# A change to a kernel

A Trainium2 kernel in raw Bass. Each change is traced through the code before it is run; then its result is given, and at the end why.

## The inputs

From the reference program:

~~~python
kernel_name = 'mk_xattn_seq_d1_seqx_r2_a89edc'
_drawn_inputs = setup_inputs
def setup_inputs(seed: int=0):
    np.random.seed(seed)
    _w = jnp.asarray
    def _rec_inputs():
        import jax
        import jax.numpy as jnp
        _rk = jax.random.key(seed)
        x = -0.0003929 + 0.9999 * jax.random.normal(jax.random.fold_in(_rk, 1), (16, 512, 512), jnp.float32)
        _lenS = 512 - jax.random.randint(jax.random.fold_in(_rk, 7), (16,), 0, max(1, 512 // 4) + 1, jnp.int32)
        _lenS2 = 512 - jax.random.randint(jax.random.fold_in(_rk, 8), (16,), 0, max(1, 512 // 4) + 1, jnp.int32)
        _ctx_1024P = jax.random.normal(jax.random.fold_in(_rk, 11), (16, 16, 512), jnp.float32)
        _ctx_1024c = jax.random.dirichlet(jax.random.fold_in(_rk, 511), 0.3 * jnp.ones((16,), jnp.float32), (16, 512))
        _ctx_1024t = jnp.einsum('bsk,bkd->bsd', _ctx_1024c, _ctx_1024P)
        _ctx_1024t = _ctx_1024t * jax.lax.rsqrt(jnp.mean(jnp.square(_ctx_1024t)) + 1e-12) * 0.953939
        ctx_1024 = 0.000227908 + 0.99994 * (_ctx_1024t + 0.3 * jax.random.normal(jax.random.fold_in(_rk, 611), (16, 512, 512), jnp.float32))
        itok_BxS_0_255 = jax.random.randint(jax.random.fold_in(_rk, 12), (16, 512), 0, 128, jnp.int32)
        return (x, ctx_1024, itok_BxS_0_255)
    x, ctx_1024, itok_BxS_0_255 = _rec_inputs()
    def _L0_xattn_setup():
        import jax, jax.numpy as jnp
        import numpy as np
        import math
        EPS_RMS = 1.1920929e-07
        EPS_DEN = 1e-06
        def rmsnorm(x, gamma):
            ms = jnp.mean(x * x, axis=-1, keepdims=True)
            return x * jax.lax.rsqrt(ms + EPS_RMS) * gamma
        key = jax.random.key(seed)
        ks = jax.random.split(key, 8)
        B, T, K, D = (4, 2048, 128, 512)
        x_tokens = jax.random.normal(ks[0], (B, T, D), dtype=jnp.float32)
        ctx = jax.random.normal(ks[1], (B, K, D), dtype=jnp.float32)
        idx = jnp.sort(jax.random.randint(ks[2], (B, T), 0, K), axis=-1)
        s = 1.0 / math.sqrt(D)
        Wq = jax.random.normal(ks[3], (D, D), dtype=jnp.float32) * s
        Wk = jax.random.normal(ks[4], (D, D), dtype=jnp.float32) * s
        Wv = jax.random.normal(ks[5], (D, D), dtype=jnp.float32) * s
        Wo = jax.random.normal(ks[6], (D, D), dtype=jnp.float32) * s
        return {'x_tokens': x_tokens, 'ctx': ctx, 'ctx_index_per_token': idx, 'gamma_q': jnp.ones((D,), jnp.float32), 'gamma_kv': jnp.ones((D,), jnp.float32), 'Wq': Wq, 'Wk': Wk, 'Wv': Wv, 'Wo': Wo}
    _L0_xattn_all = _L0_xattn_setup()
    _L0_xattn_in = {k: v for k, v in _L0_xattn_all.items() if k in ('gamma_q', 'gamma_kv', 'Wq', 'Wk', 'Wv', 'Wo')}
    del _L0_xattn_all
    return {'x': x, 'ctx_1024': ctx_1024, 'itok_BxS_0_255': itok_BxS_0_255, 'L0_xattn_gamma_q': _L0_xattn_in['gamma_q'], 'L0_xattn_gamma_kv': _L0_xattn_in['gamma_kv'], 'L0_xattn_Wq': _L0_xattn_in['Wq'], 'L0_xattn_Wk': _L0_xattn_in['Wk'], 'L0_xattn_Wv': _L0_xattn_in['Wv'], 'L0_xattn_Wo': _L0_xattn_in['Wo']}
def setup_inputs(seed=0):
    import zlib
    import numpy as np
    out = dict(_drawn_inputs(seed))
    spreads = {'L0_xattn_gamma_q': (1.0, 0.2), 'L0_xattn_gamma_kv': (1.0, 0.2)}
    factors = {}
    for name, (base, spread) in spreads.items():
        noise = np.random.default_rng([zlib.crc32(name.encode()), seed]).standard_normal(out[name].shape)
        drawn = base * np.exp(spread * noise) if base else spread * noise
        out[name] = jnp.asarray(drawn.astype(out[name].dtype))
    for name, factor in factors.items():
        out[name] = (out[name] * factor).astype(out[name].dtype)
    return out
~~~

## The kernel

This version passes the check below. Parts that the changes do not touch are left out, as marked.

~~~python
from contextlib import ExitStack
import concourse.bass as bass
from concourse import mybir
F32 = mybir.dt.float32
F32R = mybir.dt.float32r
BF16 = mybir.dt.bfloat16
I32 = mybir.dt.int32
ALU = mybir.AluOpType
ACT = mybir.ActivationFunctionType
AX = mybir.AxisListType
EPS_RMS = 1.1920929e-07
EPS_DEN = 1e-06
B, S, D, NK, NH = 16, 512, 512, 512, 16
P = 128
HD = D // NH
C = D // P
G = C
KT = NK // P
KF = P + 2
GUARD = EPS_DEN * HD
WQ, WK, WV, WO = range(4)
HI, LO = 0, 1
TERMS = ((HI, HI), (LO, HI), (HI, LO))
def xattn_program(nc, xT, cT, c128T, idx, gq, gkv, wqT, wkT, wvT, woT, outT):
# ... lines 25 to 28 left out
    with ExitStack() as ctx:
        def sb(name, shape, dt=F32, where=ctx):
            return where.enter_context(nc.sbuf_tensor(name, shape, dt))
# ... lines 32 to 36 left out
        ones = sb("ones", [P, P])
# ... lines 38 to 67 left out
        x_in = sb("x_in", [P, 2, S])
        x_hi = sb("x_hi", [P, C, S], F32R)
        x_lo = sb("x_lo", [P, C, S], F32R)
        x_sq = sb("x_sq", [P, S])
# ... lines 72 to 84 stand in the diff
        v128 = sb("v128", [P, G, B])
        weights = stage[:].rearrange("p a (b v) s -> p (a b) v s", v=2)
# ... lines 87 to 93 stand in the diff
        r = sb("r", [P, 2, S])
        on_hi_n = sb("on_hi_n", [P, C, S], F32R)
        on_lo_n = sb("on_lo_n", [P, C, S], F32R)
        res = sb("res", [P, 2, S])
        ps = ctx.enter_context(nc.psum_tensor("ps", [P, 8, 512], F32))
        w_part = (w_hi, w_lo)
# ... lines 100 to 113 left out
        x_loaded, res_loaded, stored, keys_moved = (two(n) for n in
                                                    ("x_loaded", "res_loaded", "stored", "keys_moved"))
        ctx_loaded, idx_loaded_n = one("ctx_loaded idx_loaded_n")
        s_done, av_done, last_key_done, q_done, k_done, v_done, o_done, ss_done, guard_done, v128_done = one(
            "s_done av_done last_key_done q_done k_done v_done o_done ss_done guard_done v128_done")
        m_ready, e1_ready, o_ready, acc_ready, den_step, r_ready, guard_ready, last_key_built = one(
            "m_ready e1_ready o_ready acc_ready den_step r_ready guard_ready last_key_built")
        rms_step, mask_step, k_lo_ready, q_lo_ready, out_ready, v128_ready = one(
            "rms_step mask_step k_lo_ready q_lo_ready out_ready v128_ready")
        w_ready, x_hi_ready, x_sq_ready, csq_ready, root_ready, kn_hi_ready, k_hi_ready = one(
            "w_ready x_hi_ready x_sq_ready csq_ready root_ready kn_hi_ready k_hi_ready")
        q_hi_ready, v_ready, on_hi_ready = one("q_hi_ready v_ready on_hi_ready")
        settled_count, x_lo_ready, x_sum_step, e_ready, on_ready, on_lo_ready, zeroed = one(
            "settled_count x_lo_ready x_sum_step e_ready on_ready on_lo_ready zeroed")
        CHUNK_TERMS = [(c, pw, pm) for c in range(C) for pw, pm in TERMS]
        def project(out, w, g, moving_hi, moving_lo):
            moving = (moving_hi, moving_lo)
            for n, (c, part_w, part_m) in enumerate(CHUNK_TERMS):
# ... lines 132 to 147 stand in the diff
            sp.wait_ge(k_lo_ready, c * 2 + half + 1)
            settled(sp)
            for u in range(2):
                for quad in range(4):
                    j = 2 * u + quad % 2
                    sp.dma_start(
                        keys[HD * quad:HD * (quad + 1), :].rearrange("p (g j) l k -> p g j l k", j=4)
                        [:, 2 * half:2 * half + 2, j].bitcast(F32),
# ... lines 156 to 238 stand in the diff
            if not (isinstance(b, int) and b == 0 and s == 0):
                pe.wait_ge(m_ready, b * 8 + 2 * s + u - 1)
            if u == 0:
                pe.wait_ge(q_lo_ready, b * 4 + s + 1)
                pe.wait_ge(keys_moved[s // 2], b * 128 + 128)
            for v in range(2):
                for part in (HI, LO):
                    last = nc.tensor.matmul(ps[:, 2 * u + v], keys[:, 4 * s + 2 * u + v, part, 0:P],
                                            queries[:, 2 * s + u], start=part == HI, stop=part == LO)
            last.then_inc(s_done, 1)
        def sums(pe, b, g):
            if not (isinstance(b, int) and b == 0 and g == 0):
                pe.wait_ge(o_ready, b * 4 + g)
            if g == 0:
                pe.wait_ge(v_ready, b + 1)
                if not (isinstance(b, int) and b == 0):
                    pe.wait_ge(den_step, b * 3 - 2)
            pe.wait_ge(w_ready, b * 8 + 2 * g + 2)
            for j in range(4):
                h = 4 * g + j
                nc.tensor.matmul(ps[HD * j:HD * (j + 1), AV], values[:, HD * h:HD * (h + 1)],
                                 weights[:, (2 * g + j // 2) % 4, j % 2], start=True, stop=True)
            for j in range(4):
                last = nc.tensor.matmul(ps[HD * j:HD * (j + 1), DEN], den_rows[:, g],
                                        weights[:, (2 * g + j // 2) % 4, j % 2],
                                        start=g == 0, stop=g == G - 1)
            last.then_inc(av_done, 1)
        def last_key_scores(pe, b, s):
            pe.wait_ge(last_key_built, b * 2 + s // 2 + 1)
# ... lines 268 to 390 stand in the diff
            if u == 0 and s == 0:
                dve.wait_ge(mask_step, b * 4 + 4)
            if not (isinstance(b, int) and b == 0 and s < 2):
                dve.wait_ge(av_done, b * 4 + s - 1)
            nc.vector.scalar_tensor_tensor(
                out=weights[:, (2 * s + u) % 4], in0=ps[:, 2 * u:2 * u + 2], scalar=0.0,
                in1=mask[:, par].unsqueeze(1).broadcast_to([P, 2, S]),
                op0=ALU.max, op1=ALU.mult).then_inc(m_ready, 1)
        def masked_last_key(dve, b, par, s):
            dve.wait_ge(last_key_done, b * 4 + s + 1)
# ... lines 401 to 407 stand in the diff
            dve.wait_ge(e_ready, b * 4 + g + 1)
            first = isinstance(b, int) and b == 0
            if not first:
                dve.wait_ge(on_ready, b * 4 + g - 3)
            nc.vector.scalar_tensor_tensor(
                out=o[:, g], in0=e[:, g % 2], scalar=v128[:, g, bass.ds(b, 1)], in1=ps[:, AV],
                op0=ALU.mult, op1=ALU.add).then_inc(o_ready, 1)
            if g == 0:
                if not first:
                    dve.wait_ge(r_ready, b * 4)
                nc.vector.tensor_scalar(den[:], e[:, g % 2], den_sel[:, HD * g:HD * g + 1], None, ALU.mult)\
                    .then_inc(acc_ready, 1)
            else:
                dve.wait_ge(acc_ready, b * 4 + g)
# ... lines 422 to 432 stand in the diff
            if g == 0:
                dve.wait_ge(den_step, b * 3 + 3)
            if not (isinstance(b, int) and b == 0 and g < 2):
# ... lines 436 to 447 stand in the diff
                dve.wait_ge(last_key_done, c * 4 + 2 * half - 2)
            for u in range(2):
                for part in (HI, LO):
# ... lines 451 to 455 left out
                    last = nc.vector.tensor_copy(dst, src.bitcast(F32))
            last.then_inc(last_key_built, 1)
        def rms_sum(dve, k, n):
            dve.wait_ge(csq_ready, k + 1)
            if not (isinstance(k, int) and k == 0):
# ... lines 461 to 470 stand in the diff
            nc.vector.tensor_tensor(rms_t[:, 0:n], rms_r[:, 0:n], rms_r[:, 0:n], ALU.mult).then_inc(rms_step, 1)
            dve.wait_ge(rms_step, k * 8 + 4)
            nc.vector.scalar_tensor_tensor(out=rms_t[:, 0:n], in0=rms_t[:, 0:n], scalar=-0.5, in1=rms_a[:, 0:n],
                                           op0=ALU.mult, op1=ALU.mult).then_inc(rms_step, 1)
            dve.wait_ge(rms_step, k * 8 + 5)
            nc.vector.scalar_tensor_tensor(out=rms_t[:, 0:n], in0=rms_t[:, 0:n], scalar=1.5, in1=rms_r[:, 0:n],
                                           op0=ALU.add, op1=ALU.mult).then_inc(rms_step, 1)
            dve.wait_ge(rms_step, k * 8 + 6)
# ... lines 479 to 484 stand in the diff
        def keys_low(dve, c, half):
# ... lines 486 to 498 stand in the diff
            dve.wait_ge(idx_loaded_n, c * 16 + 16)
            if not (isinstance(c, int) and c == 0):
# ... lines 501 to 504 left out
            nc.vector.scalar_tensor_tensor(out=out, in0=idx_in[:], scalar=low, in1=out,
                                           op0=ALU.is_ge, op1=ALU.mult).then_inc(mask_step, 1)
        def make_mask_keys(dve, c, par):
# ... lines 508 to 595 stand in the diff
            nc.scalar.activation(w, w, ACT.Square).then_inc(w_ready, 1)
        def x_high(act, c, k):
            act.wait_ge(x_loaded[k % 2], c * 32 + 16 * (k // 2) + 16)
            if k == 0 and not (isinstance(c, int) and c == 0):
                act.wait_ge(q_done, c * 4)
            nc.scalar.activation(x_hi[:, k], x_in[:, k % 2], ACT.Copy).then_inc(x_hi_ready, 1)
        def x_square(act, c, k):
            if k == 0:
                if not (isinstance(c, int) and c == 0):
                    act.wait_ge(guard_done, c)
            elif k > 1:
                act.wait_ge(x_sum_step, c * 3 + k - 1)
            elif not (isinstance(c, int) and c == 0):
                act.wait_ge(x_sum_step, c * 3)
            nc.scalar.activation(x_sum[:] if k == 0 else x_sq[:], x_in[:, k % 2], ACT.Square)\
                .then_inc(x_sq_ready, 1)
        def ctx_square(act, k, n):
# ... lines 613 to 618 stand in the diff
            nc.scalar.activation(rms_y[:, 0:n], rms_a[:, 0:n], ACT.Sqrt).then_inc(root_ready, 1)
        def kn_high(act, k, n):
            act.wait_ge(rms_step, k * 8 + 7)
# ... lines 622 to 626 left out
            nc.scalar.activation(kn_hi[:, :, 0:n], ctx_in[:, :, 0:n], ACT.Copy).then_inc(kn_hi_ready, 1)
        def keys_high(act, c, half):
            act.wait_ge(k_done, c * 2 + half + 1)
# ... lines 630 to 690 stand in the diff
            kn_high(act, 0, B)
            for k in range(C):
                x_high(act, 0, k)
                x_square(act, 0, k)
# ... lines 695 to 706 stand in the diff
        def x_low(pool, c, k):
            pool.wait_ge(x_hi_ready, c * 4 + k + 1)
            nc.gpsimd.tensor_tensor(x_lo[:, k], x_in[:, k % 2], x_hi[:, k].bitcast(F32), ALU.subtract)\
                .then_inc(x_lo_ready, 1)
        def add_square(pool, c, k):
            pool.wait_ge(x_sq_ready, c * 4 + k + 1)
            if k > 1:
                pool.wait_ge(x_sum_step, c * 3 + k - 1)
            nc.gpsimd.tensor_tensor(x_sum[:], x_sum[:], x_sq[:], ALU.add).then_inc(x_sum_step, 1)
        def square_last_key(pool, b, s):
            pool.wait_ge(e1_ready, b * 4 + s + 1)
            nc.gpsimd.tensor_tensor(e[:, s % 2], e[:, s % 2], e[:, s % 2], ALU.mult).then_inc(e_ready, 1)
        def normalize(pool, b, g):
            pool.wait_ge(r_ready, b * 4 + g + 1)
            pool.wait_ge(o_ready, b * 4 + g + 1)
            nc.gpsimd.tensor_tensor(r[:, g % 2], o[:, g], r[:, g % 2], ALU.mult).then_inc(on_ready, 1)
        def output_low(pool, b, g):
# ... lines 724 to 746 stand in the diff
            nc.gpsimd.memset(keys[:].bitcast(F32), 0.0).then_inc(zeroed, 1)
            nc.gpsimd.memset(last_key[:].bitcast(F32), 0.0).then_inc(zeroed, 1)
            for k in range(C):
                x_low(pool, 0, k)
# ... lines 751 to 759 stand in the diff
                     + [f"{n}{t}" for t in range(KT) for n in ("below", "mask")]
                     + [n for g in range(G) for n in [f"m{g}{t}" for t in range(KT)]
                        + [f"den{g}", f"inv{g}", f"on{g}", f"on_lo{g}"]]
# ... lines 763 to 1048 left out
~~~

## The check

Each version is built for the chip and then run in the instruction-level simulator with its race detector on. The run must end, and the outputs must be finite and agree with the reference within bounds. A version can fail by a data race, a semaphore race, a deadlock, NaN or inf, wrong values, a read of memory that it has not written, or a refusal by the build. The simulator fills memory that was never written with NaN and refuses most reads of bytes that still belong to an earlier tile.

## Change 1, to the kernel above

~~~diff
--- before.py
+++ after.py
@@ -72,13 +72,13 @@
         x_sum = sb("x_sum", [P, S])
         queries = sb("queries", [P, 2 * G, S], F32R)
         ctx_in = sb("ctx_in", [P, C, KF])
-        csq = sb("csq", [P, C, KF])
         csum = sb("csum", [P, KF])
         rms_a, rms_r, rms_t = (sb(f"rms_{n}", [P, KF]) for n in "art")
         rms_y = csum
         kn_hi = sb("kn_hi", [P, C, KF], F32R)
         kn_lo = sb("kn_lo", [P, C, KF], F32R)
         k_parts = sb("k_parts", [P, G, 2, KF], F32R)
+        csq = k_parts[:, :, 0].bitcast(F32)
         keys = sb("keys", [P, NH, 2, KF], F32R)
         last_key = sb("last_key", [P, 2 * G, 2, P], F32R)
         values = sb("values", [P, D])
@@ -87,7 +87,7 @@
         idx_in = sb("idx_in", [P, S], I32)
         mask = sb("mask", [P, 2, S], BF16)
         mask_last = sb("mask_last", [P, S], BF16)
-        guard = sb("guard", [P, S])
+        guard = sb("guard", [P, 2, S])
         e = sb("e", [P, 2, S])
         o = sb("o", [P, G, S])
         den = sb("den", [P, S])
@@ -132,16 +132,21 @@
                 last = nc.tensor.matmul(out, w_part[part_w][:, w, c, g * P:(g + 1) * P], moving[part_m][:, c],
                                         start=n == 0, stop=n == len(CHUNK_TERMS) - 1)
             return last
-        BANK = (6, 7)
+        Q_BANK, K_BANK, O_BANK, LAST_KEY_BANK = (6, 7, 6, 6), (6, 7), (6, 7, 6, 7), (6, 6, 7, 7)
+        V_BANK, RMS_BANK, GUARD_BANK, V128_BANK = 7, 7, 6, 6
         AV, DEN = 4, 5
         def batches(eng, step):
-            step(eng, 0, 0, False, True)
-            step(eng, 1, 1, True, True)
+            step(eng, 0, 0)
+            step(eng, 1, 1)
             with eng.Fori(0, (B - 4) // 2) as k:
-                step(eng, k * 2 + 2, 0, True, True)
-                step(eng, k * 2 + 3, 1, True, True)
-            step(eng, B - 2, 0, True, True)
-            step(eng, B - 1, 1, True, False)
+                step(eng, k * 2 + 2, 0)
+                step(eng, k * 2 + 3, 1)
+            step(eng, B - 2, 0)
+            step(eng, B - 1, 1)
+        def has_before(b, n):
+            return not isinstance(b, int) or b - n >= 0
+        def has_after(b, n):
+            return not isinstance(b, int) or b + n < B
         def settled(eng):
             eng.sem_inc(settled_count, 1)
         def move_keys(sp, c, half):
@@ -156,83 +161,90 @@
                         k_parts[HD * j:HD * (j + 1), 2 * half:2 * half + 2].bitcast(F32)).then_inc(keys_moved[half], 16)
         def load_x(sp, c, k):
             sp.dma_start(x_in[:, k % 2], x_dram[bass.ds(c, 1), :, k].squeeze(0)).then_inc(x_loaded[k % 2], 16)
-        def load_ctx_idx(sp, c):
+        def load_ctx(sp, c):
             sp.dma_start(ctx_in[:], c_dram[bass.ds(c, 1), :, :, 0:KF].squeeze(0)).then_inc(ctx_loaded, 16)
+        def load_idx(sp, c):
             sp.dma_start(idx_in[:], idx[bass.ds(c, 1)].partition_broadcast(P).squeeze(1))\
                 .then_inc(idx_loaded_n, 16)
         def load_residual(sp, b, g):
-            if g >= 2:
-                sp.wait_ge(stored[g % 2], b * 32 + 16)
+            if g >= 2 or has_before(b, 1):
+                sp.wait_ge(stored[g % 2], b * 32 + 16 * (g // 2))
                 settled(sp)
             sp.dma_start(res[:, g % 2], x_dram[bass.ds(b, 1), :, g].squeeze(0)).then_inc(res_loaded[g % 2], 16)
         def store_output(sp, b, g):
             sp.wait_ge(out_ready, b * 4 + g + 1)
             settled(sp)
             sp.dma_start(out_dram[bass.ds(b, 1), :, g].squeeze(0), res[:, g % 2]).then_inc(stored[g % 2], 16)
-        def sync_step(sp, b, par, has_prev, has_next):
+        def load_x_when_free(sp, c, k, n):
+            sp.wait_ge(x_lo_ready, n + 1)
+            settled(sp)
+            sp.wait_ge(x_sq_ready, n + 1)
+            settled(sp)
+            load_x(sp, c, k)
+        def store_and_load_residuals(sp, b):
+            for g in range(2):
+                store_output(sp, b, g)
+                load_residual(sp, b, g + 2)
+        def sync_step(sp, b, par):
             c = b + 1
-            if has_next:
-                sp.wait_ge(rms_step, c * 8 + 8)
+            if has_after(b, 1):
+                for k in range(2, 4):
+                    load_x_when_free(sp, c, k, c * 4 + k - 2)
+            if has_before(b, 2):
+                for g in range(2, 4):
+                    store_output(sp, b - 2, g)
+            if has_before(b, 1):
+                for g in range(2):
+                    load_residual(sp, b - 1, g)
+            if has_after(b, 2):
+                for k in range(2):
+                    load_x_when_free(sp, c + 1, k, c * 4 + k + 2)
+                sp.wait_ge(rms_step, c * 8 + 16)
                 settled(sp)
-                sp.wait_ge(mask_step, c * 4)
-                settled(sp)
-                load_ctx_idx(sp, c)
-                for k in range(2):
-                    sp.wait_ge(x_lo_ready, b * 4 + k + 3)
-                    settled(sp)
-                    sp.wait_ge(x_sq_ready, b * 4 + k + 3)
-                    settled(sp)
-                    load_x(sp, c, k)
-            if has_prev:
-                load_residual(sp, b - 1, 0)
-                load_residual(sp, b - 1, 1)
-            if has_next:
-                for k in range(2, 4):
-                    sp.wait_ge(x_lo_ready, c * 4 + k - 1)
-                    settled(sp)
-                    sp.wait_ge(x_sq_ready, c * 4 + k - 1)
-                    settled(sp)
-                    load_x(sp, c, k)
+                load_ctx(sp, c + 1)
+            if has_after(b, 1):
                 sp.wait_ge(s_done, b * 8 + 4)
                 settled(sp)
                 sp.wait_ge(last_key_built, b * 2 + 1)
                 settled(sp)
                 move_keys(sp, c, 0)
-            if has_prev:
-                for g in range(4):
-                    store_output(sp, b - 1, g)
-                    if g < 2:
-                        load_residual(sp, b - 1, g + 2)
-            if has_next:
                 sp.wait_ge(s_done, b * 8 + 8)
                 settled(sp)
                 sp.wait_ge(last_key_built, b * 2 + 2)
                 settled(sp)
                 move_keys(sp, c, 1)
-            if has_prev:
-                for i in range(2):
-                    sp.wait_ge(stored[i], b * 32)
-                    settled(sp)
+            if has_after(b, 2):
+                sp.wait_ge(mask_step, c * 4 + 4)
+                settled(sp)
+                load_idx(sp, c + 1)
+            if has_before(b, 1):
+                store_and_load_residuals(sp, b - 1)
         def narrow_sync(sp):
             sp.dma_start(ctx_in[:, :, 0:B], c128T.rearrange("(c p) b -> p c b", p=P)).then_inc(ctx_loaded, 16)
             for k in range(2):
                 load_x(sp, 0, k)
+            load_idx(sp, 0)
             sp.wait_ge(rms_step, 8)
-            load_ctx_idx(sp, 0)
+            load_ctx(sp, 0)
             for k in range(2, 4):
-                sp.wait_ge(x_lo_ready, k - 1)
-                sp.wait_ge(x_sq_ready, k - 1)
-                load_x(sp, 0, k)
+                load_x_when_free(sp, 0, k, k - 2)
+            for k in range(2):
+                load_x_when_free(sp, 1, k, k + 2)
+            sp.wait_ge(rms_step, 16)
+            load_ctx(sp, 1)
             sp.wait_ge(zeroed, 2)
             for half in range(2):
                 move_keys(sp, 0, half)
+            sp.wait_ge(mask_step, 4)
+            load_idx(sp, 1)
             batches(sp, sync_step)
+            for g in range(2, 4):
+                store_output(sp, B - 2, g)
             for g in range(2):
                 load_residual(sp, B - 1, g)
-            for g in range(4):
+            store_and_load_residuals(sp, B - 1)
+            for g in range(2, 4):
                 store_output(sp, B - 1, g)
-                if g < 2:
-                    load_residual(sp, B - 1, g + 2)
             for i in range(2):
                 sp.wait_ge(stored[i], 32 * B)
         def scores(pe, b, s, u):
@@ -268,123 +280,132 @@
             n = 0
             for u in range(2):
                 for part in (HI, LO):
-                    last = nc.tensor.matmul(ps[:, BANK[int(s > 0)]], last_key[:, 2 * s + u, part],
+                    last = nc.tensor.matmul(ps[:, LAST_KEY_BANK[s]], last_key[:, 2 * s + u, part],
                                             queries[:, 2 * s + u], start=n == 0, stop=n == 3)
                     n += 1
             last.then_inc(last_key_done, 1)
-        def pe_queries(pe, c, g, bank):
+        def pe_queries(pe, c, g):
             if g == 0:
                 pe.wait_ge(x_lo_ready, c * 4 + 4)
-            project(ps[:, BANK[bank]], WQ, g, x_hi, x_lo).then_inc(q_done, 1)
-        def pe_keys(pe, c, half, bank):
+            project(ps[:, Q_BANK[g]], WQ, g, x_hi, x_lo).then_inc(q_done, 1)
+        def pe_keys(pe, c, half):
             for gi in range(2):
-                last = project(ps[:, BANK[bank], 256 * gi:256 * gi + KF], WK, 2 * half + gi, kn_hi, kn_lo)
+                last = project(ps[:, K_BANK[half], 256 * gi:256 * gi + KF], WK, 2 * half + gi, kn_hi, kn_lo)
             last.then_inc(k_done, 1)
-        def pe_output(pe, b, g, bank):
-            project(ps[:, BANK[bank]], WO, g, on_hi_n, on_lo_n).then_inc(o_done, 1)
-        def pe_rms(pe, k, n, bank):
+        def pe_values(pe):
+            for n, (ch, part_w, part_k) in enumerate(CHUNK_TERMS):
+                last = nc.tensor.matmul(ps[:, V_BANK], (kn_hi, kn_lo)[part_k][:, ch, 0:P],
+                                        w_part[part_w][:, WV, ch], start=n == 0, stop=n == len(CHUNK_TERMS) - 1)
+            last.then_inc(v_done, 1)
+        def pe_output(pe, b, g):
+            project(ps[:, O_BANK[g]], WO, g, on_hi_n, on_lo_n).then_inc(o_done, 1)
+        def pe_rms(pe, k, n):
             pe.wait_ge(rms_step, k * 8 + 1)
-            nc.tensor.matmul(ps[:, BANK[bank], 0:n], ones[:], csum[:, 0:n], start=True, stop=True)\
+            nc.tensor.matmul(ps[:, RMS_BANK, 0:n], ones[:], csum[:, 0:n], start=True, stop=True)\
                 .then_inc(ss_done, 1)
-        def pe_step(pe, b, par, has_prev, has_next):
+        def pe_guard(pe, c):
+            pe.wait_ge(x_sum_step, c * 3 + 3)
+            nc.tensor.matmul(ps[:, GUARD_BANK], ones[:], x_sum[:], start=True, stop=True).then_inc(guard_done, 1)
+        def pe_step(pe, b, par):
             c = b + 1
             scores(pe, b, 0, 0)
             scores(pe, b, 0, 1)
+            if has_before(b, 1):
+                sums(pe, b - 1, 3)
             pe.wait_ge(q_lo_ready, b * 4 + 4)
-            pe.wait_ge(x_sum_step, b * 3 + 3)
-            nc.tensor.matmul(ps[:, BANK[1]], ones[:], x_sum[:], start=True, stop=True).then_inc(guard_done, 1)
-            if has_prev:
-                sums(pe, b - 1, 3)
             last_key_scores(pe, b, 0)
-            pe.wait_ge(e1_ready, b * 4 + 1)
-            for n, (ch, part_w, part_k) in enumerate(CHUNK_TERMS):
-                last = nc.tensor.matmul(ps[:, BANK[0]], (kn_hi, kn_lo)[part_k][:, ch, 0:P],
-                                        w_part[part_w][:, WV, ch], start=n == 0, stop=n == len(CHUNK_TERMS) - 1)
-            last.then_inc(v_done, 1)
+            if has_before(b, 2):
+                pe.wait_ge(out_ready, b * 4 - 6)
+            elif has_before(b, 1):
+                pe.wait_ge(e1_ready, b * 4)
+            pe_values(pe)
+            if has_before(b, 2):
+                pe.wait_ge(e1_ready, b * 4 + 1)
+                pe_output(pe, b - 2, 2)
+                pe.wait_ge(v_ready, b + 1)
+                pe_output(pe, b - 2, 3)
             scores(pe, b, 1, 0)
             scores(pe, b, 1, 1)
             sums(pe, b, 0)
-            pe.wait_ge(guard_ready, b + 1)
+            if has_before(b, 2):
+                pe.wait_ge(out_ready, b * 4 - 5)
+            else:
+                pe.wait_ge(e1_ready, b * 4 + 1)
             last_key_scores(pe, b, 1)
-            if has_next:
-                pe.wait_ge(v_ready, b + 1)
-                pe_rms(pe, c + 1, KF, 0)
+            if has_before(b, 2):
+                pe.wait_ge(out_ready, b * 4 - 4)
+            if has_after(b, 1):
+                pe_rms(pe, c + 1, KF)
                 pe.wait_ge(e1_ready, b * 4 + 2)
-                pe_queries(pe, c, 0, 1)
+                pe_queries(pe, c, 0)
                 pe.wait_ge(rms_step, c * 8 + 10)
-                pe_queries(pe, c, 1, 0)
+                pe_queries(pe, c, 1)
+                pe.wait_ge(q_lo_ready, c * 4 + 1)
+                pe_guard(pe, c)
             scores(pe, b, 2, 0)
             scores(pe, b, 2, 1)
             sums(pe, b, 1)
-            if has_next:
-                pe.wait_ge(q_lo_ready, c * 4 + 1)
-            else:
-                pe.wait_ge(e1_ready, b * 4 + 2)
+            if has_after(b, 1):
+                pe.wait_ge(q_lo_ready, c * 4 + 2)
             last_key_scores(pe, b, 2)
-            if has_next:
-                pe.wait_ge(q_lo_ready, c * 4 + 2)
+            if has_after(b, 1):
+                pe.wait_ge(guard_ready, c + 1)
                 pe.wait_ge(rms_step, c * 8 + 16)
-                pe_keys(pe, c, 0, 0)
+                pe_keys(pe, c, 0)
                 pe.wait_ge(e1_ready, b * 4 + 3)
-                pe_keys(pe, c, 1, 1)
+                pe_keys(pe, c, 1)
                 pe.wait_ge(k_lo_ready, c * 2 + 1)
-                pe_queries(pe, c, 2, 0)
-            if has_prev:
-                pe.wait_ge(on_lo_ready, b * 4)
-                if has_next:
-                    pe.wait_ge(k_lo_ready, c * 2 + 2)
-                else:
-                    pe.wait_ge(e1_ready, b * 4 + 3)
-                pe_output(pe, b - 1, 0, 1)
-                if has_next:
-                    pe.wait_ge(q_lo_ready, c * 4 + 3)
-                else:
-                    pe.wait_ge(v_ready, b + 1)
-                pe_output(pe, b - 1, 1, 0)
+                pe_queries(pe, c, 2)
             scores(pe, b, 3, 0)
             scores(pe, b, 3, 1)
             sums(pe, b, 2)
-            if has_prev:
-                pe.wait_ge(out_ready, b * 4 - 3)
+            if has_after(b, 1):
+                pe.wait_ge(k_lo_ready, c * 2 + 2)
             else:
-                pe.wait_ge(k_lo_ready, c * 2 + 2)
+                pe.wait_ge(e1_ready, b * 4 + 3)
             last_key_scores(pe, b, 3)
-            if has_prev:
-                pe.wait_ge(out_ready, b * 4 - 2)
-                pe_output(pe, b - 1, 2, 0)
+            if has_before(b, 1):
+                pe.wait_ge(on_lo_ready, b * 4)
+                if has_after(b, 1):
+                    pe.wait_ge(q_lo_ready, c * 4 + 3)
+                pe_output(pe, b - 1, 0)
                 pe.wait_ge(e1_ready, b * 4 + 4)
-                pe_output(pe, b - 1, 3, 1)
-            if has_next:
-                if has_prev:
-                    pe.wait_ge(out_ready, b * 4 - 1)
+                pe_output(pe, b - 1, 1)
+            if has_after(b, 1):
+                if has_before(b, 1):
+                    pe.wait_ge(out_ready, b * 4 - 3)
                 else:
                     pe.wait_ge(q_lo_ready, c * 4 + 3)
-                pe_queries(pe, c, 3, 0)
+                pe_queries(pe, c, 3)
         def narrow_pe(pe):
-            pe_rms(pe, 0, B, 0)
+            pe_rms(pe, 0, B)
             pe.wait_ge(rms_step, 8)
             for g in range(G):
-                last = project(ps[:, BANK[1], B * g:B * (g + 1)], WV, g, kn_hi[:, :, 0:B], kn_lo[:, :, 0:B])
+                last = project(ps[:, V128_BANK, B * g:B * (g + 1)], WV, g, kn_hi[:, :, 0:B], kn_lo[:, :, 0:B])
             last.then_inc(v128_done, 1)
-            pe_rms(pe, 1, KF, 0)
+            pe_rms(pe, 1, KF)
             pe.wait_ge(v128_ready, 1)
-            pe_queries(pe, 0, 0, 1)
+            pe_queries(pe, 0, 0)
             pe.wait_ge(rms_step, 10)
-            pe_queries(pe, 0, 1, 0)
+            pe_queries(pe, 0, 1)
+            pe.wait_ge(q_lo_ready, 1)
+            pe_guard(pe, 0)
             pe.wait_ge(rms_step, 16)
+            pe.wait_ge(guard_ready, 1)
+            pe_keys(pe, 0, 0)
             pe.wait_ge(q_lo_ready, 2)
-            pe_keys(pe, 0, 0, 0)
-            pe_keys(pe, 0, 1, 1)
+            pe_keys(pe, 0, 1)
             pe.wait_ge(k_lo_ready, 1)
-            pe_queries(pe, 0, 2, 0)
+            pe_queries(pe, 0, 2)
             pe.wait_ge(q_lo_ready, 3)
-            pe_queries(pe, 0, 3, 0)
+            pe_queries(pe, 0, 3)
             batches(pe, pe_step)
             sums(pe, B - 1, 3)
-            pe.wait_ge(on_lo_ready, 4 * B)
-            for g in range(G):
-                pe.wait_ge(out_ready, 4 * B - 4 + max(g - 1, 0))
-                pe_output(pe, B - 1, g, 1 - g % 2)
+            for b, g in ((B - 2, 2), (B - 2, 3), (B - 1, 0), (B - 1, 1), (B - 1, 2), (B - 1, 3)):
+                if b == B - 1 and g == 0:
+                    pe.wait_ge(on_lo_ready, 4 * B)
+                pe.wait_ge(out_ready, b * 4 + g - 1)
+                pe_output(pe, b, g)
         def masked_scores(dve, b, par, s, u):
             n = b * 8 + 2 * s + u
             dve.wait_ge(s_done, n + 1)
@@ -401,7 +422,7 @@
             if not (isinstance(b, int) and b == 0 and s < 2):
                 dve.wait_ge(acc_ready, b * 4 + s - 1)
             nc.vector.scalar_tensor_tensor(
-                out=e[:, s % 2], in0=ps[:, BANK[int(s > 0)]], scalar=0.0, in1=mask_last[:],
+                out=e[:, s % 2], in0=ps[:, LAST_KEY_BANK[s]], scalar=0.0, in1=mask_last[:],
                 op0=ALU.max, op1=ALU.mult).then_inc(e1_ready, 1)
         def add_last_key(dve, b, g):
             dve.wait_ge(av_done, b * 4 + g + 1)
@@ -422,11 +443,12 @@
                 nc.vector.scalar_tensor_tensor(
                     out=den[:], in0=e[:, g % 2], scalar=den_sel[:, HD * g:HD * g + 1], in1=den[:],
                     op0=ALU.mult, op1=ALU.add).then_inc(acc_ready, 1)
-        def denominators(dve, b):
+        def denominators(dve, b, par):
             dve.wait_ge(acc_ready, b * 4 + 4)
             nc.vector.tensor_tensor(den[:], ps[:, DEN], den[:], ALU.add).then_inc(den_step, 1)
             dve.wait_ge(den_step, b * 3 + 1)
-            nc.vector.tensor_tensor(den[:], den[:], guard[:], ALU.max).then_inc(den_step, 1)
+            nc.vector.tensor_tensor(den[:], den[:], guard[:, par], ALU.max).then_inc(den_step, 1)
+        def invert_denominators(dve, b):
             dve.wait_ge(den_step, b * 3 + 2)
             nc.vector.reciprocal(den[:], den[:]).then_inc(den_step, 1)
         def spread(dve, b, g):
@@ -436,12 +458,12 @@
                 dve.wait_ge(on_lo_ready, b * 4 + g - 1)
             settled(dve)
             nc.vector.stream_shuffle(r[:, g % 2], den[:], [8 * g] * HD).then_inc(r_ready, 1)
-        def dve_guard(dve, b):
-            dve.wait_ge(guard_done, b + 1)
-            if not (isinstance(b, int) and b == 0):
-                dve.wait_ge(den_step, b * 3 - 1)
-            nc.vector.tensor_scalar(guard[:], ps[:, BANK[1]], GUARD / D, GUARD * EPS_RMS, ALU.mult, ALU.add)\
-                .then_inc(guard_ready, 1)
+        def dve_guard(dve, c, par):
+            dve.wait_ge(guard_done, c + 1)
+            if has_before(c, 2):
+                dve.wait_ge(den_step, c * 3 - 4)
+            nc.vector.tensor_scalar(guard[:, par], ps[:, GUARD_BANK], GUARD / D, GUARD * EPS_RMS,
+                                    ALU.mult, ALU.add).then_inc(guard_ready, 1)
         def build_last_key(dve, c, half):
             dve.wait_ge(keys_moved[half], c * 128 + 128)
             if not (isinstance(c, int) and c == 0):
@@ -461,10 +483,11 @@
                 dve.wait_ge(rms_step, k * 8)
             nc.vector.tensor_reduce(csum[:, 0:n], csq[:, :, 0:n].rearrange("p c k -> p k c"),
                                     axis=AX.X, op=ALU.add).then_inc(rms_step, 1)
+        def rms_mean(dve, k, n):
+            dve.wait_ge(ss_done, k + 1)
+            nc.vector.tensor_scalar(rms_a[:, 0:n], ps[:, RMS_BANK, 0:n], 1.0 / D, EPS_RMS, ALU.mult, ALU.add)\
+                .then_inc(rms_step, 1)
         def rms_scale(dve, k, n):
-            dve.wait_ge(ss_done, k + 1)
-            nc.vector.tensor_scalar(rms_a[:, 0:n], ps[:, BANK[0], 0:n], 1.0 / D, EPS_RMS, ALU.mult, ALU.add)\
-                .then_inc(rms_step, 1)
             dve.wait_ge(root_ready, k + 1)
             nc.vector.reciprocal(rms_r[:, 0:n], rms_y[:, 0:n]).then_inc(rms_step, 1)
             dve.wait_ge(rms_step, k * 8 + 3)
@@ -479,6 +502,7 @@
             nc.vector.tensor_tensor(ctx_in[:, :, 0:n], ctx_in[:, :, 0:n],
                                     rms_t[:, 0:n].unsqueeze(1).broadcast_to([P, C, n]), ALU.mult)\
                 .then_inc(rms_step, 1)
+        def kn_low(dve, k, n):
             dve.wait_ge(kn_hi_ready, k + 1)
             nc.vector.tensor_tensor(kn_lo[:, :, 0:n], ctx_in[:, :, 0:n], kn_hi[:, :, 0:n].bitcast(F32),
                                     ALU.subtract).then_inc(rms_step, 1)
@@ -486,13 +510,13 @@
             dve.wait_ge(k_hi_ready, c * 2 + half + 1)
             nc.vector.tensor_tensor(
                 k_parts[:, 2 * half:2 * half + 2, LO],
-                ps[:, BANK[half]].rearrange("p (g k) -> p g k", g=2)[:, :, 0:KF],
+                ps[:, K_BANK[half]].rearrange("p (g k) -> p g k", g=2)[:, :, 0:KF],
                 k_parts[:, 2 * half:2 * half + 2, HI].bitcast(F32), ALU.subtract).then_inc(k_lo_ready, 1)
-        def queries_low(dve, c, g, bank):
+        def queries_low(dve, c, g):
             dve.wait_ge(q_hi_ready, c * 4 + g + 1)
             for u in range(2):
                 at, to = slice(64 * u, 64 * u + 64), slice(64 - 64 * u, 128 - 64 * u)
-                last = nc.vector.tensor_tensor(queries[to, 2 * g + u], ps[at, BANK[bank]],
+                last = nc.vector.tensor_tensor(queries[to, 2 * g + u], ps[at, Q_BANK[g]],
                                                queries[at, 2 * g + u].bitcast(F32), ALU.subtract)
             last.then_inc(q_lo_ready, 1)
         def make_mask(dve, c, out, n, low, high):
@@ -508,88 +532,105 @@
             make_mask(dve, c, mask[:, par], 0, low_high[:, 0, 0:1], low_high[:, 1, 0:1])
         def make_mask_last(dve, c):
             make_mask(dve, c, mask_last[:], 1, float(P - 1), float(P + 1))
-        def add_residual(dve, b, g, bank):
+        def add_residual(dve, b, g):
             dve.wait_ge(o_done, b * 4 + g + 1)
             dve.wait_ge(res_loaded[g % 2], b * 32 + 16 * (g // 2) + 16)
-            nc.vector.tensor_tensor(res[:, g % 2], ps[:, BANK[bank]], res[:, g % 2], ALU.add).then_inc(out_ready, 1)
-        def dve_step(dve, b, par, has_prev, has_next):
+            nc.vector.tensor_tensor(res[:, g % 2], ps[:, O_BANK[g]], res[:, g % 2], ALU.add).then_inc(out_ready, 1)
+        def dve_step(dve, b, par):
             c = b + 1
             masked_scores(dve, b, par, 0, 0)
+            queries_low(dve, b, 3)
             masked_scores(dve, b, par, 0, 1)
-            if has_prev:
+            if has_before(b, 1):
                 add_last_key(dve, b - 1, 3)
-                denominators(dve, b - 1)
-            dve_guard(dve, b)
             masked_last_key(dve, b, par, 0)
+            if has_before(b, 1):
+                denominators(dve, b - 1, 1 - par)
+            if has_after(b, 1):
+                rms_sum(dve, c + 1, KF)
             build_last_key(dve, b, 1)
-            if has_next:
-                rms_sum(dve, c + 1, KF)
+            if has_before(b, 1):
+                invert_denominators(dve, b - 1)
+                spread(dve, b - 1, 0)
+            if has_before(b, 2):
+                add_residual(dve, b - 2, 2)
+            if has_before(b, 1):
+                spread(dve, b - 1, 1)
+            if has_before(b, 2):
+                add_residual(dve, b - 2, 3)
             masked_scores(dve, b, par, 1, 0)
             masked_scores(dve, b, par, 1, 1)
+            add_last_key(dve, b, 0)
             masked_last_key(dve, b, par, 1)
-            if has_next:
+            if has_after(b, 1):
+                rms_mean(dve, c + 1, KF)
+            if has_before(b, 1):
+                spread(dve, b - 1, 2)
+            if has_after(b, 1):
                 rms_scale(dve, c + 1, KF)
-            if has_prev:
-                spread(dve, b - 1, 0)
-                spread(dve, b - 1, 1)
-            if has_next:
-                queries_low(dve, c, 0, 1)
-                queries_low(dve, c, 1, 0)
-            if has_prev:
-                spread(dve, b - 1, 2)
+            if has_before(b, 1):
                 spread(dve, b - 1, 3)
-            add_last_key(dve, b, 0)
+            if has_after(b, 1):
+                kn_low(dve, c + 1, KF)
+                queries_low(dve, c, 0)
+                queries_low(dve, c, 1)
+                dve_guard(dve, c, 1 - par)
             masked_scores(dve, b, par, 2, 0)
             masked_scores(dve, b, par, 2, 1)
+            add_last_key(dve, b, 1)
             masked_last_key(dve, b, par, 2)
-            add_last_key(dve, b, 1)
-            if has_next:
+            if has_after(b, 1):
                 keys_low(dve, c, 0)
+                make_mask_keys(dve, c, 1 - par)
                 keys_low(dve, c, 1)
-                queries_low(dve, c, 2, 0)
-                make_mask_keys(dve, c, 1 - par)
-            if has_prev:
-                add_residual(dve, b - 1, 0, 1)
-                add_residual(dve, b - 1, 1, 0)
+                queries_low(dve, c, 2)
             masked_scores(dve, b, par, 3, 0)
             masked_scores(dve, b, par, 3, 1)
+            add_last_key(dve, b, 2)
             masked_last_key(dve, b, par, 3)
-            add_last_key(dve, b, 2)
-            if has_prev:
-                add_residual(dve, b - 1, 2, 0)
-                add_residual(dve, b - 1, 3, 1)
-            if has_next:
+            if has_after(b, 1):
                 make_mask_last(dve, c)
-                queries_low(dve, c, 3, 0)
                 build_last_key(dve, c, 0)
+            if has_before(b, 1):
+                add_residual(dve, b - 1, 0)
+                add_residual(dve, b - 1, 1)
         def narrow_dve(dve):
             dve.wait_ge(wlo_ready, 4)
             rms_sum(dve, 0, B)
+            rms_mean(dve, 0, B)
             rms_scale(dve, 0, B)
+            kn_low(dve, 0, B)
             dve.wait_ge(v128_done, 1)
-            nc.vector.tensor_copy(v128[:], ps[:, BANK[1], 0:G * B].rearrange("p (g b) -> p g b", g=G))\
+            nc.vector.tensor_copy(v128[:], ps[:, V128_BANK, 0:G * B].rearrange("p (g b) -> p g b", g=G))\
                 .then_inc(v128_ready, 1)
             dve.wait_ge(v128_ready, 1)
             dve.wait_ge(low_high_ready, 1)
             dve.wait_ge(den_sel_ready, 1)
             rms_sum(dve, 1, KF)
+            rms_mean(dve, 1, KF)
             rms_scale(dve, 1, KF)
+            kn_low(dve, 1, KF)
             make_mask_keys(dve, 0, 0)
             make_mask_last(dve, 0)
-            queries_low(dve, 0, 0, 1)
-            queries_low(dve, 0, 1, 0)
+            queries_low(dve, 0, 0)
+            queries_low(dve, 0, 1)
+            dve_guard(dve, 0, 0)
             keys_low(dve, 0, 0)
             keys_low(dve, 0, 1)
-            queries_low(dve, 0, 2, 0)
-            queries_low(dve, 0, 3, 0)
+            queries_low(dve, 0, 2)
             build_last_key(dve, 0, 0)
             batches(dve, dve_step)
             add_last_key(dve, B - 1, 3)
-            denominators(dve, B - 1)
-            for g in range(G):
-                spread(dve, B - 1, g)
-            for g in range(G):
-                add_residual(dve, B - 1, g, 1 - g % 2)
+            denominators(dve, B - 1, 1)
+            invert_denominators(dve, B - 1)
+            spread(dve, B - 1, 0)
+            spread(dve, B - 1, 1)
+            add_residual(dve, B - 2, 2)
+            add_residual(dve, B - 2, 3)
+            spread(dve, B - 1, 2)
+            spread(dve, B - 1, 3)
+            for g in range(G):
+                add_residual(dve, B - 1, g)
         def square_weights(act, b, s, u):
             act.wait_ge(m_ready, b * 8 + 2 * s + u + 1)
             w = weights[:, (2 * s + u) % 4]
@@ -613,6 +654,9 @@
             act.wait_ge(ctx_loaded, k * 16 + 16)
             if not (isinstance(k, int) and k == 0):
                 act.wait_ge(rms_step, k * 8 - 7)
+            if not (isinstance(k, int) and k < 2):
+                for half in range(2):
+                    act.wait_ge(keys_moved[half], k * 128 - 128)
             nc.scalar.activation(csq[:, :, 0:n], ctx_in[:, :, 0:n], ACT.Square).then_inc(csq_ready, 1)
         def root(act, k, n):
             act.wait_ge(rms_step, k * 8 + 2)
@@ -630,61 +674,62 @@
             if not (isinstance(c, int) and c == 0):
                 act.wait_ge(keys_moved[half], c * 128)
             nc.scalar.activation(k_parts[:, 2 * half:2 * half + 2, HI],
-                                 ps[:, BANK[half]].rearrange("p (g k) -> p g k", g=2)[:, :, 0:KF],
+                                 ps[:, K_BANK[half]].rearrange("p (g k) -> p g k", g=2)[:, :, 0:KF],
                                  ACT.Copy).then_inc(k_hi_ready, 1)
-        def queries_high(act, c, g, bank):
+        def queries_high(act, c, g):
             act.wait_ge(q_done, c * 4 + g + 1)
             for u in range(2):
                 at = slice(64 * u, 64 * u + 64)
-                last = nc.scalar.activation(queries[at, 2 * g + u], ps[at, BANK[bank]], ACT.Copy)
+                last = nc.scalar.activation(queries[at, 2 * g + u], ps[at, Q_BANK[g]], ACT.Copy)
             last.then_inc(q_hi_ready, 1)
         def values_out(act, b):
             act.wait_ge(v_done, b + 1)
-            nc.scalar.activation(values[:], ps[:, BANK[0]], ACT.Copy).then_inc(v_ready, 1)
+            nc.scalar.activation(values[:], ps[:, V_BANK], ACT.Copy).then_inc(v_ready, 1)
         def output_high(act, b, g):
             act.wait_ge(on_ready, b * 4 + g + 1)
             if g == 0 and not (isinstance(b, int) and b == 0):
                 act.wait_ge(o_done, b * 4)
             nc.scalar.activation(on_hi_n[:, g], r[:, g % 2], ACT.Copy).then_inc(on_hi_ready, 1)
-        def act_step(act, b, par, has_prev, has_next):
+        def act_step(act, b, par):
             c = b + 1
             square_weights(act, b, 0, 0)
             square_weights(act, b, 0, 1)
-            if has_next:
+            if has_after(b, 1):
                 ctx_square(act, c + 1, KF)
-                x_high(act, c, 0)
-                x_high(act, c, 1)
-                x_square(act, c, 0)
-                x_square(act, c, 1)
+                for k in range(2):
+                    x_high(act, c, k)
+                for k in range(2):
+                    x_square(act, c, k)
             values_out(act, b)
-            if has_next:
-                x_high(act, c, 2)
-                x_square(act, c, 2)
-                x_high(act, c, 3)
-                x_square(act, c, 3)
+            if has_after(b, 1):
+                for k in range(2, 4):
+                    x_high(act, c, k)
+                    x_square(act, c, k)
+            if has_before(b, 1):
+                output_high(act, b - 1, 0)
+                output_high(act, b - 1, 1)
             square_weights(act, b, 1, 0)
             square_weights(act, b, 1, 1)
-            if has_next:
+            if has_after(b, 1):
                 root(act, c + 1, KF)
                 kn_high(act, c + 1, KF)
-                queries_high(act, c, 0, 1)
-            if has_prev:
-                output_high(act, b - 1, 0)
-            if has_next:
-                queries_high(act, c, 1, 0)
-            if has_prev:
-                for g in range(1, G):
-                    output_high(act, b - 1, g)
+                queries_high(act, c, 0)
+            if has_before(b, 1):
+                output_high(act, b - 1, 2)
+            if has_after(b, 1):
+                queries_high(act, c, 1)
+            if has_before(b, 1):
+                output_high(act, b - 1, 3)
             square_weights(act, b, 2, 0)
             square_weights(act, b, 2, 1)
-            if has_next:
+            if has_after(b, 1):
                 keys_high(act, c, 0)
                 keys_high(act, c, 1)
-                queries_high(act, c, 2, 0)
+                queries_high(act, c, 2)
             square_weights(act, b, 3, 0)
             square_weights(act, b, 3, 1)
-            if has_next:
-                queries_high(act, c, 3, 0)
+            if has_after(b, 1):
+                queries_high(act, c, 3)
         def narrow_act(act):
             ctx_square(act, 0, B)
             root(act, 0, B)
@@ -695,12 +740,12 @@
             ctx_square(act, 1, KF)
             root(act, 1, KF)
             kn_high(act, 1, KF)
-            queries_high(act, 0, 0, 1)
-            queries_high(act, 0, 1, 0)
+            queries_high(act, 0, 0)
+            queries_high(act, 0, 1)
             keys_high(act, 0, 0)
             keys_high(act, 0, 1)
-            queries_high(act, 0, 2, 0)
-            queries_high(act, 0, 3, 0)
+            queries_high(act, 0, 2)
+            queries_high(act, 0, 3)
             batches(act, act_step)
             for g in range(G):
                 output_high(act, B - 1, g)
@@ -724,23 +769,27 @@
             pool.wait_ge(on_hi_ready, b * 4 + g + 1)
             nc.gpsimd.tensor_tensor(on_lo_n[:, g], r[:, g % 2], on_hi_n[:, g].bitcast(F32), ALU.subtract)\
                 .then_inc(on_lo_ready, 1)
-        def pool_step(pool, b, par, has_prev, has_next):
+        def normalize_groups(pool, b, groups):
+            for g in groups:
+                normalize(pool, b, g)
+            for g in groups:
+                output_low(pool, b, g)
+        def pool_step(pool, b, par):
             c = b + 1
-            if has_next:
+            if has_after(b, 1):
                 x_low(pool, c, 0)
                 x_low(pool, c, 1)
+            square_last_key(pool, b, 0)
+            if has_after(b, 1):
                 add_square(pool, c, 1)
-            square_last_key(pool, b, 0)
-            if has_next:
-                x_low(pool, c, 2)
-                add_square(pool, c, 2)
-                x_low(pool, c, 3)
-                add_square(pool, c, 3)
+                for k in range(2, 4):
+                    x_low(pool, c, k)
+                    add_square(pool, c, k)
+            if has_before(b, 1):
+                normalize_groups(pool, b - 1, (0, 1))
             square_last_key(pool, b, 1)
-            if has_prev:
-                for g in range(G):
-                    normalize(pool, b - 1, g)
-                    output_low(pool, b - 1, g)
+            if has_before(b, 1):
+                normalize_groups(pool, b - 1, (2, 3))
             square_last_key(pool, b, 2)
             square_last_key(pool, b, 3)
         def narrow_pool(pool):
@@ -751,9 +800,8 @@
                 if k:
                     add_square(pool, 0, k)
             batches(pool, pool_step)
-            for g in range(G):
-                normalize(pool, B - 1, g)
-                output_low(pool, B - 1, g)
+            normalize_groups(pool, B - 1, (0, 1))
+            normalize_groups(pool, B - 1, (2, 3))
         DVE_STEPS = (["x_lo", "x_sq", "x_sum", "guard"] + [f"q{g}" for g in range(G)]
                      + ["c_sq", "c_sum", "rms_a", "rms_r", "rms_t", "rms_u", "rms_inv", "kn", "kn_lo"]
                      + [f"k{g}" for g in range(G)] + [f"v{t}" for t in range(KT)]
~~~

### Trace

1. The diff, in order.
 - Buffers: `csq` becomes the HI half of `k_parts`; `guard` gains two slots.
 - Banks 6 and 7: `BANK` becomes named tables. `batches` drops its flags for `has_before`/`has_after`.
 - Sync: x, ctx and idx loads are prefetched a batch earlier; the stores of groups 2 and 3 move to step b+2; `load_residual` waits on `stored`.
 - PE: `pe_values`, `pe_guard`, and outputs 2 and 3 of b-2 move into step b; bank waits are rewritten.
 - DVE: `denominators` is split; `rms_scale` is split in three; `queries_low(b,3)` moves to the next step; `dve_step` is reordered, including `spread`, `add_last_key` and `add_residual`.
 - Act: `ctx_square` gets `keys_moved` waits; `output_high` moves.
 - Pool: `normalize_groups` runs in pairs.

2. `csq = k_parts[:, :, 0].bitcast(F32)` is [128, 4, 130], the old shape. Can the square overwrite keys still being moved? At step b, k = b+2, and the wait is `keys_moved[half] >= k*128-128` = (b+1)*128, which means batch b has moved. Can `keys_high(c)` overwrite squares not yet summed? It needs `k_done`, and `pe_keys(c, 0)` waits for `rms_step` c*8+16, past the sum. For k = 0 and 1 no key move is outstanding, and k = 1 waits for `rms_step` 1. Both directions are ordered. Space: `csq` frees 2080 bytes and `guard` adds 2048.

3. `guard[:, par]`: batch c writes slot c%2. `dve_guard` waits for `den_step` c*3-4 = 3(c-2)+2, the max of c-2 that read that slot. `denominators(b-1, 1-par)` reads the slot of b-1.

4. Bank 6 in step b, for a middle trip:
 - Last key 0 follows `q_lo_ready` b*4+4.
 - Output (b-2,2) follows `e1_ready` b*4+1.
 - Last key 1 follows `out_ready` b*4-5 = 4(b-2)+3.
 - Query 0 follows `e1_ready` b*4+2, guard follows `q_lo_ready` c*4+1, and keys 0 follow `guard_ready` c+1.
 - Query 2 follows `k_lo_ready` c*2+1, output (b-1,0) follows `q_lo_ready` c*4+3, and query 3 follows `out_ready` b*4-3.

 Each names the previous reader of bank 6.

5. Bank 7 likewise:
 - Values follow `out_ready` b*4-6 = 4(b-2)+2.
 - Output (b-2,3) follows `v_ready` b+1, and rms follows `out_ready` b*4-4.
 - Query 1 follows `rms_step` c*8+10, and last key 2 follows `q_lo_ready` c*4+2.
 - Keys 1 follow `e1_ready` b*4+3, last key 3 follows `k_lo_ready` c*2+2, and output (b-1,1) follows `e1_ready` b*4+4.

 At b = 0, values follow `keys_low(0,1)`. PE has waited for `q_lo_ready` 4, whose increment comes later on the Vector queue, and the Trainium skill gives that queue as strict FIFO. No conflict is found here.

6. Sync: are the residual slots free? `load_residual(b-1, 0)` waits for `stored[0]` (b-1)*32, which is both stores of every batch through b-2; the store of (b-2,2) is issued earlier in the same step. Group 2 waits for +16, the store of group 0. For x, the loads of c, k=2 wait for `x_lo_ready` and `x_sq_ready` c*4+1. ctx c+1 waits for `rms_step` c*8+16, the end of `kn_low`. These are consistent.

7. The reordered `dve_step`. Does moving `add_last_key(dve, b, 0)` ahead of part of the spreads respect `den`? In the new order, after `masked_scores(1,1)` come `add_last_key(dve, b, 0)`, `masked_last_key(dve, b, par, 1)`, `rms_mean`, `spread(dve, b - 1, 2)`, `rms_scale`, `spread(dve, b - 1, 3)`. Only spreads 0 and 1 of b-1 stand before it. The old step had all four spreads ahead of `add_last_key(dve, b, 0)`.

8. The body of `add_last_key` at g = 0 is unchanged: `if not first: dve.wait_ge(r_ready, b * 4)`, and then `tensor_scalar(den[:], ...)` overwrites `den`. The printed increment of `r_ready` is in `spread`: `stream_shuffle(r[:, g % 2], den[:], ...).then_inc(r_ready, 1)`, once per group.

9. Counts by hand.
 - Step 0: `first` is true, so there is no wait, and no spread runs.
 - Step 1: `denominators(0)`, `invert_denominators(0)`, `spread(0,0)` and `spread(0,1)` bring `r_ready` to 2. At `add_last_key(1,0)`, `first` is false because b = 1, so the wait is `r_ready >= 4`. The third and fourth increments come from `spread(0,2)` and `spread(0,3)`, which stand later in the same Vector stream.

 The engine blocks on its own later instructions.

10. Could step 1 reach that line at all, or stop sooner?
 - `masked_scores(1,0,0)` has keys 1 moved in sync step 0; `queries_low(1,3)` has `pe_queries(1,3)` from PE step 0.
 - `denominators(0)` has `av_done` 4 from `sums(0,3)` in PE step 1.
 - `rms_sum(3)` needs ctx index 3, loaded in sync step 0, and `keys_moved` 256, from the two moves there.
 - `sums(1,0)` waits for `v_ready` 2, from `values_out(1)`, and `den_step` 1. The o-write of `add_last_key(1,0)` waits for `on_ready` 1, which Pool supplies from `r_ready` 1.

 So the stream arrives at the `r_ready` wait, with no dependence left but its own.

11. Could another engine raise `r_ready`? Pool and PE only wait on it or its products; the printed increment is `spread` alone, and the total of 4 per batch agrees with `normalize`'s `r_ready` b*4+g+1. The wait can never be met in any middle trip either: at b the count is 4(b-1)+2 against 4b.

12. The remaining tail is sound: PE waits 57, 58, 59, 60, 61, 62 on `out_ready` each match the bank's previous output, and the tail's spreads interleave with `add_residual(14, ...)` without a cycle. `on_hi_n` is protected by `o_done` b*4.

13. Weighing: banks, the `csq` alias and loads hold where printed. The one fault is certain on every schedule: at step 1 Vector waits for `r_ready` 4 while the spreads that would raise it from 2 are queued behind the wait. All other engines then starve. The wait also keeps `den` from being overwritten early, so no wrong value is reached first. The forecast is a deadlock.

Verdict before the run: it deadlocks (chance of passing: 3 in 100).

### Result

The version deadlocked.

~~~text
DeadlockException: Deadlock detected!
simulate(): machine quiescent with 8 timeline(s) still parked — deadlock:
  Core 0: DVE waits for an instruction of its own.
  The program has branches, so an instruction said to be still to come may never run.
  Core 0: DVE is stuck at I-2129 (TensorScalarPtr, kernel.py:439): r_ready (Sem146) is 2 and must be >= 4. DVE I-2137 (StreamShuffle, kernel.py:460) would add 1, but comes 5 instructions after this wait, on the same engine; 21 more instructions would add to it.
  Core 0: PE is stuck at I-3886 (EventSemaphore, just before kernel.py:132): e1_ready (Sem142) is 5 and must be >= 6. DVE I-2132 (TensorScalarPtr, kernel.py:424) would add 1, but comes 2 instructions after I-2129, where DVE is stuck; 18 more instructions would add to it.
  Core 0: SP is stuck at I-195 (EventSemaphore, just before kernel.py:165): rms_step (Sem149) is 25 and must be >= 32. DVE I-2134 (TensorScalarPtr, kernel.py:488) would add 1, but comes 3 instructions after I-2129, where DVE is stuck; 30 more instructions would add to it.
  Core 0: ACT is stuck at I-1310 (Activation, kernel.py:663): rms_step (Sem149) is 25 and must be >= 26. DVE I-2134 (TensorScalarPtr, kernel.py:488) would add 1, but comes 3 instructions after I-2129, where DVE is stuck; 30 more instructions would add to it.
  Core 0: PL is stuck at I-871 (TensorTensor, kernel.py:763): e1_ready (Sem142) is 5 and must be >= 6. DVE I-2132 (TensorScalarPtr, kernel.py:424) would add 1, but comes 2 instructions after I-2129, where D
~~~

## Trying a fix

Steps 7 to 9 found this fault. The message ties to them: DVE I-2129 waits for r_ready 4 at count 2, and StreamShuffle I-2137 comes later on DVE. A repair must restore all four spreads before add_last_key(dve, b, 0); weakening its wait would expose den to overwriting.

~~~diff
--- before.py
+++ after.py
@@ -561,14 +561,14 @@
             masked_scores(dve, b, par, 1, 0)
             masked_scores(dve, b, par, 1, 1)
+            masked_last_key(dve, b, par, 1)
+            if has_after(b, 1):
+                rms_mean(dve, c + 1, KF)
+            if has_before(b, 1):
+                spread(dve, b - 1, 2)
+            if has_after(b, 1):
+                rms_scale(dve, c + 1, KF)
+            if has_before(b, 1):
+                spread(dve, b - 1, 3)
             add_last_key(dve, b, 0)
-            masked_last_key(dve, b, par, 1)
-            if has_after(b, 1):
-                rms_mean(dve, c + 1, KF)
-            if has_before(b, 1):
-                spread(dve, b - 1, 2)
-            if has_after(b, 1):
-                rms_scale(dve, c + 1, KF)
-            if has_before(b, 1):
-                spread(dve, b - 1, 3)
             if has_after(b, 1):
                 kn_low(dve, c + 1, KF)
~~~

All four spreads now precede the wait for r_ready b*4. They need only on_lo_ready of groups 0 and 1, which Pool supplies before square_last_key(b, 1). PE needs o_ready b*4+1 first at sums(b, 1), after the moved call, and masked_last_key(b, 1) writes the other slot of e. Counts and space do not change. The remaining risk is a bank or semaphore fault in the prefetching that the early deadlock hid. Chance of passing: 80 in 100.

The patched version passed the check.

The run confirms that the moved call cures the deadlock; the patched version was not run on a chip. It gives up the early place of the whole call, although only the write of `den` needs the four spreads; the write of `o` could have stayed early in a split helper. So the forecast's "must restore all four spreads before add_last_key(dve, b, 0)" is too strict: it holds for the write of `den` alone. The forecast's "They need only on_lo_ready of groups 0 and 1" is false for spreads 0 and 1: they wait for groups 2 and 3 of b-2, and spread 0 also for `den_step`.

## Why change 1 failed

The deciding rule: an in-order queue cannot pass a wait whose missing increments come only from instructions behind it. The Trainium skill's TensorE page and its PSUM page give the Vector queue as strict FIFO, so a chip would hang too (not run). Before the change the wait in `add_last_key` was the same, but all four spreads of the previous batch preceded the call at g = 0.

The trace in hindsight. Steps 7 to 9 decided it, and the runs bear them out.

Step 13 says "All other engines then starve", which the first message bears out for PE, SP, ACT and Pool.

Step 1 is loose in two places: only x chunks 0 and 1 are loaded a batch earlier, while chunks 2 and 3 of c are still loaded in step b, and the value projection already stood in step b before the change. Neither touches the forecast.

The failing run did not get past step 1, so it left the bank, `csq` and load findings of steps 2 to 6 open for later batches, and the tail of step 12 unreached. The `o_done` line named there stands in `output_high`. The patched version keeps all those lines and passed, so no fault is known there.

To carry over. When calls on one engine are reordered, check each wait that may now stand before one of its increments, whether its own call moved or the call that increments did. Count the increments that the same engine still issues before the wait, with those that other engines can supply, starting at the first step where the wait is active.
